# A change to a kernel

A Trainium2 kernel in Tile for eight cores. Each change is traced through the code before it is run; then its result is given, and at the end why.

## The inputs

From the reference program:

~~~python
kernel_name = 'mk_decoder_postln_d1_seqx_r4_445c36'
~~~

The reference program's inputs, by name, type and shape, before any split over the cores:

~~~text
x: bfloat16 [4, 512, 512]
ctx_1024: bfloat16 [4, 512, 256]
L0_attn_log_decay: bfloat16 [16]
L0_attn_Wq: bfloat16 [512, 512]
L0_attn_Wk: bfloat16 [512, 512]
L0_attn_Wv: bfloat16 [512, 512]
L0_attn_Wo: bfloat16 [512, 512]
L0_attn_Wg1: bfloat16 [512, 32]
L0_attn_Wg2: bfloat16 [32, 512]
L0_attn_norm_w: bfloat16 [512]
L0_xattn_Wq: bfloat16 [128, 256]
L0_xattn_bq: bfloat16 [128]
L0_xattn_Wk: bfloat16 [128, 256]
L0_xattn_bk: bfloat16 [128]
L0_ffn_gate_w: bfloat16 [512, 1536]
L0_ffn_up_w: bfloat16 [512, 1536]
L0_ffn_down_w: bfloat16 [1536, 512]
L0_ffn_gate_scale: bfloat16 [1536]
L0_ffn_up_scale: bfloat16 [1536]
L0_ffn_down_scale: bfloat16 [512]
~~~

## The kernel

This version passes the check below.

~~~python
import numpy as np
from concourse import bass, mybir
BF = mybir.dt.bfloat16
F32 = mybir.dt.float32
I16 = mybir.dt.int16
ACT = mybir.ActivationFunctionType
ALU = mybir.AluOpType
AX = mybir.AxisListType
ET = mybir.EngineType
GROUPS = [list(range(8))]
EPS = 1e-5
def input_shard_spec():
    b = ("core_a", "core_b")
    return {
        "x": (b, "hbm", None),
        "ctx_1024": (b, None, None),
        "L0_ffn_gate_w": (b, "hbm"),
        "L0_ffn_up_w": (b, "hbm"),
        "L0_ffn_down_w": (b, "hbm"),
        "L0_ffn_down_scale": ("hbm",),
        "L0_ffn_gate_scale": ("hbm",),
        "L0_ffn_up_scale": (b,),
    }
def _constants():
    p = np.arange(128)
    hm = ((p[:, None] // 32) == np.arange(4)[None, :]).astype(np.float32)
    c = np.zeros((128, 168), np.float32)
    c[:, 0:4] = hm / 128.0
    c[:, 32:36] = hm
    c[:, 37] = 1.0
    c[:, 40:168] = 0.5 * ((p[:, None] % 32) == (p[None, :] // 32))
    return c
def kernel(tc, ins, outs):
    nc = tc.nc
    out = outs[0]
    import ml_dtypes
    cb_np = _constants()
    cb_dram = nc.inline_tensor(cb_np.astype(ml_dtypes.bfloat16), name="consts_bf")
    with tc.sbuf_pool(name="sb", bufs=1) as sb, tc.sbuf_pool(name="wk", bufs=3) as wk, tc.psum_pool(
        name="ps", bufs=7
    ) as psp, tc.psum_pool(name="pw", bufs=1) as pwp:
        W1 = [sb.tile([128, 8, 768], BF, name=f"W1{i}") for i in range(2)]
        W2 = sb.tile([128, 8, 768], BF, name="W2")
        rS = sb.tile([128, 8, 128], BF, name="rS")
        every = [sb.tile([128, 8, 256], BF, name=f"every{j}") for j in range(4)]
        with tc.collective(
            replica_groups=GROUPS, shared_outs=[rS[:], W1[0][:], W1[1][:], W2[:], *[e[:] for e in every]], sems=8
        ) as cc, tc.manual_schedule(engines={ET.PE, ET.Activation, ET.DVE, ET.Pool}):
            _body(tc, ins, out, sb, wk, psp, pwp, cc, W1, W2, rS, every, cb_dram)
def _body(tc, ins, out, sb, wk, psp, pwp, cc, W1, W2, rS, every, cb_dram):
    nc = tc.nc
    sp, act, pool, dve, pe = nc.sync, nc.scalar, nc.gpsimd, nc.vector, nc.tensor
    def ps(shape, dt=F32):
        return psp.tile(shape, dt, tag="ps", name="ps")
    def bcast(dst, src, k):
        inc = cc.remote_dma_broadcast_einops(dst[:], src, remote_sem=cc.sems[k], repeat="R p f -> S p R f")
        cc.wait_inc(cc.sems[k], inc, acquire=[dst[:]])
    def t_(shape, name, dt=BF):
        return sb.tile(shape, dt, name=name)
    ctx = t_([128, 4, 256], "ctx")
    xwq = t_([128, 256], "xwq")
    xwk = t_([128, 256], "xwk")
    bq = t_([128, 1], "bq")
    bk = t_([128, 1], "bk")
    cb = t_([128, 168], "cb")
    xa = t_([128, 2, 512], "xa")
    wq = t_([128, 4, 512], "wq")
    wkk = t_([128, 4, 512], "wkk")
    wv = t_([128, 4, 512], "wv")
    wo = t_([128, 4, 512], "wo")
    wg1 = t_([128, 4, 32], "wg1")
    wg2 = t_([32, 512], "wg2")
    nw = t_([128, 128], "nw")
    ldb = t_([128, 16], "ldb")
    fw1 = t_([128, 1536], "fw1")
    fw2 = t_([128, 3, 256], "fw2")
    us = t_([128, 3], "us")
    us32 = t_([128, 3], "us32", F32)
    gs = t_([128, 768], "gs")
    qg = t_([128, 768], "qg")
    fs2 = t_([128, 256], "fs2")
    def kt(w):
        return w[:, :].rearrange("(k p) e -> p k e", p=128)
    ld = ins["L0_attn_log_decay"]
    sp.dma_start(out=xa[:], in_=ins["x"][0].rearrange("(t p) d -> p t d", p=128))
    act.dma_start(out=ldb[:], in_=ld[None, :].broadcast_to([128, 16]))
    act.preload_act_table_set("natural_log_exp_and_others")
    sp.dma_start(out=wkk[:, 0:2, :], in_=kt(ins["L0_attn_Wk"])[:, 0:2, :])
    sp.dma_start(out=wkk[:, 2:4, :], in_=kt(ins["L0_attn_Wk"])[:, 2:4, :])
    sp.dma_start(out=cb[:], in_=cb_dram[:, :])
    sp.dma_start(out=wg1[:], in_=kt(ins["L0_attn_Wg1"]))
    sp.dma_start(out=wv[:], in_=kt(ins["L0_attn_Wv"]))
    sp.dma_start(out=wg2[:], in_=ins["L0_attn_Wg2"][:, :])
    sp.dma_start(out=wq[:], in_=kt(ins["L0_attn_Wq"]))
    sp.dma_start(out=ctx[:], in_=ins["ctx_1024"][0].rearrange("(t p) c -> p t c", p=128))
    sp.dma_start(out=xwq[:], in_=ins["L0_xattn_Wq"][:, :])
    sp.dma_start(out=xwk[:], in_=ins["L0_xattn_Wk"][:, :])
    sp.dma_start(out=bq[:], in_=ins["L0_xattn_bq"][:].unsqueeze(1))
    sp.dma_start(out=bk[:], in_=ins["L0_xattn_bk"][:].unsqueeze(1))
    sp.dma_start(out=fw1[:, 0:768], in_=ins["L0_ffn_gate_w"][:, :])
    sp.dma_start(out=gs[:], in_=ins["L0_ffn_gate_scale"][None, :].broadcast_to([128, 768]))
    sp.dma_start(out=fw1[:, 768:1536], in_=ins["L0_ffn_up_w"][:, :])
    sp.dma_start(
        out=nw[:], in_=ins["L0_attn_norm_w"][:].rearrange("(e c) -> e c", e=4).unsqueeze(1).broadcast_to([4, 32, 128])
    )
    sp.dma_start(out=wo[:], in_=kt(ins["L0_attn_Wo"]))
    sp.dma_start(out=fw2[:], in_=ins["L0_ffn_down_w"][:, :].rearrange("(t p) o -> p t o", p=128))
    sp.dma_start(out=us[:], in_=ins["L0_ffn_up_scale"][:].rearrange("(t p) -> p t", p=128))
    sp.dma_start(out=fs2[:], in_=ins["L0_ffn_down_scale"][None, :].broadcast_to([128, 256]))
    ident = t_([128, 128], "ident")
    hmask = cb[:, 32:36]
    wu = t_([128, 512], "wu")
    epsc = t_([128, 1], "epsc", F32)
    ones = t_([128, 1], "ones")
    mhalf = t_([128, 1], "mhalf", F32)
    dve.memset(wu[:], 0.0)
    dve.memset(epsc[:], EPS)
    dve.memset(ones[:], 1.0)
    dve.memset(mhalf[:], -0.5)
    pw = pwp.tile([128, 512], F32, name="pw")
    for _ in range(5):
        pe.matmul(pw[:], lhsT=wu[:, 0:128], rhs=wu[:], start=True, stop=True)
    def warm(n):
        for _ in range(n):
            pe.matmul(pw[:], lhsT=wu[:, 0:128], rhs=wu[:], start=True, stop=True)
    diff = t_([128, 128], "diff", F32)
    kidx = t_([128, 1], "kidx", F32)
    qidx = t_([128, 128], "qidx", F32)
    pool.iota(diff[:], [[1, 128]], base=0, channel_multiplier=-1, allow_small_or_imprecise_dtypes=True)
    dve.tensor_scalar(ident[:], diff[:], 0.0, None, ALU.is_equal)
    dve.tensor_scalar(diff[:], diff[:], 0.0, None, ALU.max)
    pool.iota(kidx[:], [[0, 1]], base=127, channel_multiplier=-1, allow_small_or_imprecise_dtypes=True)
    pool.iota(qidx[:], [[1, 128]], base=1, channel_multiplier=0, allow_small_or_imprecise_dtypes=True)
    dmat = t_([128, 4, 4, 128], "dmat")
    prod = t_([128, 4, 4, 128], "prod", F32)
    ldb32 = t_([128, 16], "ldb32", F32)
    lm = t_([128, 4, 4], "lm", F32)
    ldp32 = t_([128, 4], "ldp32", F32)
    kd = t_([128, 16], "kd", F32)
    cdec = t_([128, 4], "cdec", F32)
    qdec = t_([128, 4, 128], "qdec")
    qprod = t_([128, 4, 128], "qprod", F32)
    def ld_lane():
        dve.tensor_tensor(
            lm[:], ldb32[:].rearrange("p (e h) -> p e h", h=4), hmask.unsqueeze(1).broadcast_to([128, 4, 4]), ALU.mult
        )
        dve.tensor_reduce(ldp32[:], lm[:], AX.X, ALU.add)
    def q_prod(eng):
        eng.tensor_tensor(
            qprod[:], qidx[:].unsqueeze(1).broadcast_to([128, 4, 128]),
            ldp32[:].unsqueeze(2).broadcast_to([128, 4, 128]), ALU.mult,
        )
    ldh = ldb32[:].rearrange("p (e h) -> p h e", h=4)
    def decay_prod(i, eng):
        eng.tensor_tensor(
            prod[:, i, :, :], diff[:].unsqueeze(1).broadcast_to([128, 4, 128]),
            ldh[:, i, :].unsqueeze(2).broadcast_to([128, 4, 128]), ALU.mult,
        )
    def decay_exp(i):
        act.activation(dmat[:, i, :, :], prod[:, i, :, :], ACT.Exp)
    def decay_mask(i):
        pool.affine_select(
            dmat[:, i, :, :], dmat[:, i, :, :], pattern=[[0, 4], [1, 128]], compare_op=ALU.is_ge, fill=0.0, base=0,
            channel_multiplier=-1,
        )
    xT = t_([128, 4, 256], "xT")
    ktok = t_([128, 2, 512], "ktok")
    v = t_([128, 2, 512], "v")
    kd_t = t_([128, 2, 512], "kd_t")
    kT = t_([128, 4, 256], "kT")
    qT = t_([128, 4, 256], "qT")
    def transpose4(src):
        p1 = ps([128, 4, 128], BF)
        for k in range(4):
            pe.transpose(p1[:, k, :], src(k), ident[:])
        return p1
    def evac(eng, dst, src):
        if eng is act:
            act.activation(dst, src, ACT.Copy)
        else:
            dve.tensor_copy(dst, src)
    def square(eng, dst, src):
        if eng is act:
            act.activation(dst, src, ACT.Square)
        else:
            eng.tensor_tensor(dst, src, src, ALU.mult)
    P = {}
    def scores4(j):
        scores(j)
    def x_tr(t):
        P["x", t] = transpose4(lambda k: xa[:, t, k * 128 : (k + 1) * 128])
    def x_ev(t, eng):
        evac(eng, xT[:, :, t * 128 : (t + 1) * 128], P["x", t][:])
    def k_tr(t):
        P["kt", t] = transpose4(lambda k: ktok[:, t, k * 128 : (k + 1) * 128])
    def kt_ev(t, eng):
        evac(eng, kT[:, :, t * 128 : (t + 1) * 128], P["kt", t][:])
    def v_proj(t):
        p1 = P["v", t] = ps([128, 512])
        for k in range(4):
            pe.matmul(p1[:], lhsT=xT[:, k, t * 128 : (t + 1) * 128], rhs=wv[:, k, :], start=k == 0, stop=k == 3)
    def v_silu(t):
        act.activation(v[:, t, :], P["v", t][:], ACT.Silu)
    def k_proj(k2):
        if k2 == 0:
            for t in range(2):
                P["k", t] = ps([128, 512])
        for t in range(2):
            for k in (2 * k2, 2 * k2 + 1):
                pe.matmul(
                    P["k", t][:], lhsT=xT[:, k, t * 128 : (t + 1) * 128], rhs=wkk[:, k, :], start=k == 0, stop=k == 3
                )
    def k_silu(t):
        act.activation(ktok[:, t, :], P["k", t][:], ACT.Silu)
    def k_decay(t, eng):
        eng.tensor_tensor(
            kd_t[:, t, :].rearrange("p (h d) -> p h d", h=16),
            ktok[:, t, :].rearrange("p (h d) -> p h d", h=16),
            kd[:].unsqueeze(2).broadcast_to([128, 16, 32]),
            ALU.mult,
        )
    s0c = t_([128, 4, 32], "s0c", F32)
    snd32 = t_([128, 4, 32], "snd32", F32)
    snd = t_([128, 4, 32], "snd")
    def state():
        pS = P["S"] = ps([128, 2, 4, 32])
        for t in range(2):
            for et in range(4):
                for hh in range(4):
                    e = slice((et * 4 + hh) * 32, (et * 4 + hh) * 32 + 32)
                    pe.matmul(
                        pS[32 * hh : 32 * hh + 32, t, et, :], lhsT=kd_t[:, t, e], rhs=v[:, t, e], start=True, stop=True
                    )
    def s_mix():
        pS = P["S"]
        dve.tensor_tensor(snd32[:], pS[:, 0, :, :], cdec[:].unsqueeze(2).broadcast_to([128, 4, 32]), ALU.mult)
        dve.tensor_tensor(snd[:], snd32[:], pS[:, 1, :, :], ALU.add)
    def s_send():
        bcast(rS, snd[:].rearrange("p e d -> p (e d)"), 0)
    def s_own():
        act.activation(s0c[:], P["S"][:, 0, :, :], ACT.Copy)
    def q_proj(j):
        p1 = P["q", j] = ps([128, 4, 128])
        for et in range(4):
            for k in range(4):
                pe.matmul(
                    p1[:, et, :], lhsT=wq[:, k, et * 128 : (et + 1) * 128], rhs=xT[:, k, j * 128 : (j + 1) * 128],
                    start=k == 0, stop=k == 3,
                )
    def q_silu(j):
        act.activation(qT[:, :, j * 128 : (j + 1) * 128], P["q", j][:], ACT.Silu)
    qd = t_([128, 4, 2, 128], "qd")
    def q_decay(j, eng):
        eng.tensor_tensor(qd[:, :, j, :], qT[:, :, j * 128 : (j + 1) * 128], qdec[:], ALU.mult)
    sc = [t_([128, 4, 4, 128], f"sc{j}") for j in range(2)]
    pb = {}
    def scores(j, hhs=range(4)):
        cs = slice(j * 128, (j + 1) * 128)
        for hh in hhs:
            pb[j, hh] = ps([128, 4, 128])
        for et in range(4):
            for hh in hhs:
                r = slice(32 * hh, 32 * hh + 32)
                pe.matmul(pb[j, hh][:, et, :], lhsT=kT[r, et, cs], rhs=qT[r, et, cs], start=True, stop=True)
    raws = {}
    def decay_raw(j, hh):
        raws[j, hh] = wk.tile([128, 4, 128], BF, name="raw", bufs=4)
        act.activation(raws[j, hh][:], pb[j, hh][:], ACT.Copy)
    def decay_pool(j, hh):
        pool.tensor_tensor(sc[j][:, hh, :, :], raws[j, hh][:], dmat[:, hh, :, :], ALU.mult)
    def decayed(j, hh):
        dve.tensor_tensor(sc[j][:, hh, :, :], pb[j, hh][:], dmat[:, hh, :, :], ALU.mult)
    qw1 = t_([128, 1536], "qw1")
    qw2 = t_([128, 768], "qw2")
    qw2s = t_([128, 3, 256], "qw2s")
    def quant_step(dst, src):
        b = wk.tile([128, 768], BF, name="qb", bufs=3)
        dve.tensor_scalar(b[:].bitcast(I16), src.bitcast(I16), 0x7F80, 0x0040, ALU.bitwise_and, ALU.bitwise_or)
        dve.tensor_scalar(b[:], b[:], 1.5 * 2.0**-6, 16.0, ALU.max, ALU.mult)
        g = wk.tile([128, 768], BF, name="qg", bufs=3)
        return b, g
    qup = {}
    f2 = fw2[:].rearrange("p t o -> p (t o)")
    wsrc = [fw1[:, 0:768], fw1[:, 768:1536], f2]
    wdst = [qw1[:, 0:768], qw1[:, 768:1536], qw2[:]]
    def quant_a(i):
        qup[i] = quant_step(None, wsrc[i])
    def quant_b(i, eng):
        b, g = qup[i]
        eng.tensor_tensor(g[:], wsrc[i], b[:], ALU.add)
    def quant_c(i, eng):
        b, g = qup[i]
        eng.tensor_tensor(wdst[i], g[:], b[:], ALU.subtract)
    def quant_d():
        dve.tensor_copy(us32[:], us[:])
        for t in range(3):
            dve.scalar_tensor_tensor(
                qw2s[:, t, :], qw2[:, t * 256 : (t + 1) * 256], us32[:, t : t + 1], fs2[:], ALU.mult, ALU.mult
            )
    def quant_g(eng):
        eng.tensor_tensor(qg[:], qw1[:, 0:768], gs[:], ALU.mult)
    def w_send(i):
        bcast((W1[0], W1[1], W2)[i], (qg[:], wdst[1], qw2s[:].rearrange("p t o -> p (t o)"))[i], 1 + i)
    ctxT = t_([128, 2, 512], "ctxT")
    xwT = t_([128, 4, 128], "xwT")
    bq32 = t_([128, 2], "bq32", F32)
    qk = [t_([128, 512], f"xqk{i}") for i in range(2)]
    att = t_([128, 4, 512], "att")
    asum = t_([128, 4], "asum", F32)
    amax = t_([128, 4], "amax", F32)
    arec = t_([128, 4], "arec", F32)
    attT = t_([128, 4, 512], "attT")
    def ctx_tr(c2):
        P["c", c2] = transpose4(lambda t: ctx[:, t, c2 * 128 : (c2 + 1) * 128])
    def ctx_ev(c2, eng):
        evac(eng, ctxT[:, c2, :], P["c", c2][:].rearrange("p a b -> p (a b)"))
    def xw_tr():
        P["xw"] = transpose4(lambda j: (xwq, xwk)[j // 2][:, (j % 2) * 128 : (j % 2) * 128 + 128])
    def xw_ev(eng):
        evac(eng, xwT[:], P["xw"][:])
    def xqk(i):
        p1 = P["xqk", i] = ps([128, 512])
        for c2 in range(2):
            pe.matmul(p1[:], lhsT=xwT[:, i * 2 + c2, :], rhs=ctxT[:, c2, :], start=c2 == 0, stop=c2 == 1)
    def xqk_ev(i, eng):
        if eng is act:
            act.activation(qk[i][:], P["xqk", i][:], ACT.Identity, bias=bq32[:, i : i + 1])
        else:
            dve.tensor_scalar(qk[i][:], P["xqk", i][:], bq32[:, i : i + 1], None, ALU.add)
    def energy(t):
        p1 = ps([128, 512])
        pe.matmul(p1[:], lhsT=qk[0][:, t * 128 : (t + 1) * 128], rhs=qk[1][:], start=True, stop=True)
        pe_[t] = p1
    def energy_max(t):
        dve.tensor_reduce(amax[:, t : t + 1], pe_[t][:], AX.X, ALU.max, negate=True)
    pe_ = {}
    def energy_exp(t):
        act.activation(att[:, t, :], pe_[t][:], ACT.Exp, bias=amax[:, t : t + 1], accum_out=asum[:, t : t + 1])
    dg = t_([128, 4, 128], "dg")
    def att_norm(t):
        dve.reciprocal(arec[:, t : t + 1], asum[:, t : t + 1])
        dve.tensor_scalar(dg[:, t, :], ident[:], arec[:, t : t + 1], None, ALU.mult)
    def att_tr(t):
        if t == 0:
            for n in range(4):
                pa[n] = ps([128, 4, 128])
        for n in range(4):
            pe.matmul(
                pa[n][:, t, :], lhsT=att[:, t, n * 128 : (n + 1) * 128], rhs=dg[:, t, :], start=True, stop=t != n
            )
            if t == n:
                pe.matmul(pa[n][:, t, :], lhsT=ident[:], rhs=ident[:], start=False, stop=True)
    pa = {}
    def att_ev(n, eng):
        evac(eng, attT[:, n, :], pa[n][:].rearrange("p a b -> p (a b)"))
    g1 = t_([32, 256], "g1")
    gt = t_([128, 4, 256], "gt")
    def gate1(j):
        p1 = P["g1", j] = ps([128, 512])
        for k in range(4):
            pe.matmul(
                p1[0:32, 0:128], lhsT=wg1[:, k, :], rhs=xT[:, k, j * 128 : (j + 1) * 128], start=k == 0, stop=k == 3
            )
    def g1_ev(j, eng):
        evac(eng, g1[:, j * 128 : (j + 1) * 128], P["g1", j][0:32, 0:128])
    def gate2(j):
        p1 = P["g2", j] = ps([128, 4, 128])
        for et in range(4):
            pe.matmul(
                p1[:, et, :], lhsT=wg2[:, et * 128 : (et + 1) * 128], rhs=g1[:, j * 128 : (j + 1) * 128], start=True,
                stop=True,
            )
    def g_tanh(j):
        act.activation(gt[:, :, j * 128 : (j + 1) * 128], P["g2", j][:], ACT.Tanh, scale=0.5)
    pv = nc.gpsimd.partition_id()
    rv = rS[:, bass.ds((pv // 2) * 2, 1), :].rearrange("p o (t e) -> p (o t) e", t=4)
    fl = cb[:, bass.ds(36 + pv % 2, 1)]
    flag = t_([128, 1], "flag")
    Sc = [t_([128, 4, 32], f"Sc{j}") for j in range(2)]
    s1a = t_([128, 4, 32], "s1a", F32)
    def state_flags():
        pool.tensor_copy(flag[:], fl)
    def state0():
        pool.tensor_tensor(Sc[0][:], rv, flag[:].unsqueeze(1).broadcast_to([128, 4, 32]), ALU.mult)
    def state1():
        pool.tensor_tensor(s1a[:], Sc[0][:], cdec[:].unsqueeze(2).broadcast_to([128, 4, 32]), ALU.mult)
        pool.tensor_tensor(Sc[1][:], s1a[:], s0c[:], ALU.add)
    def flags():
        dve.tensor_copy(bq32[:, 0:1], bq[:])
        dve.tensor_copy(bq32[:, 1:2], bk[:])
    exn = t_([128, 128], "exn")
    exw = t_([128, 4, 128], "exw")
    def ex_scale(eng):
        eng.tensor_tensor(exn[:], nw[:], cb[:, 40:168], ALU.mult)
        eng.tensor_tensor(
            exw[:], exn[:].unsqueeze(1).broadcast_to([128, 4, 128]), hmask.unsqueeze(2).broadcast_to([128, 4, 128]),
            ALU.mult,
        )
    onT = t_([128, 4, 256], "onT")
    uT = t_([128, 4, 256], "uT")
    x2T = t_([128, 4, 256], "x2T")
    po, pm, og, osq, rst = {}, {}, {}, {}, {}
    def intra(j):
        po[j] = ps([128, 4, 128])
        for et in range(4):
            for hh in range(4):
                h = et * 4 + hh
                pe.matmul(
                    po[j][32 * hh : 32 * hh + 32, et, :], lhsT=v[:, j, h * 32 : h * 32 + 32], rhs=sc[j][:, hh, et, :],
                    start=et == 0, stop=False, skip_group_check=True,
                )
    def inter(j):
        for et in range(4):
            for hh in range(4):
                r = slice(32 * hh, 32 * hh + 32)
                pe.matmul(
                    po[j][r, et, :], lhsT=Sc[j][r, et, :], rhs=qd[r, et, j, :], start=False, stop=True,
                    skip_group_check=True,
                )
    def gated(j):
        cs = slice(j * 128, (j + 1) * 128)
        og[j] = wk.tile([128, 4, 128], BF, name="og")
        dve.scalar_tensor_tensor(og[j][:], gt[:, :, cs], 1.0, po[j][:], ALU.add, ALU.mult)
    def o_sq(j, eng):
        osq[j] = wk.tile([128, 4, 128], BF, name="osq")
        square(eng, osq[j][:], og[j][:])
    def rms(j):
        pm[j] = ps([128, 512])
        for et in range(4):
            r = slice(32 * et, 32 * et + 32)
            pe.matmul(pm[j][r, 0:128], lhsT=cb[:, 0:32], rhs=osq[j][:, et, :], start=True, stop=True)
    def rms_act(j):
        lnv = wk.tile([128, 128], F32, name="lnv")
        act.activation(lnv[:], pm[j][:, 0:128], ACT.Ln, bias=epsc[:])
        rst[j] = wk.tile([128, 128], BF, name="rst")
        act.activation(rst[j][:], lnv[:], ACT.Exp, scale=-0.5)
    def onorm(j):
        pr = ps([128, 4, 128])
        for et in range(4):
            pe.matmul(pr[:, et, :], lhsT=exw[:, et, :], rhs=rst[j][:], start=True, stop=True)
        prs[j] = pr
    prs = {}
    def onorm_ev(j):
        cs = slice(j * 128, (j + 1) * 128)
        dve.tensor_tensor(onT[:, :, cs], og[j][:], prs[j][:], ALU.mult)
    u2 = {}
    pus = {}
    def oproj_x(j):
        cs = slice(j * 128, (j + 1) * 128)
        pus[j] = ps([128, 4, 128])
        for dt in range(4):
            pe.matmul(
                pus[j][:, dt, :], lhsT=ident[:], rhs=xT[:, dt, cs], start=dt == 0, stop=False, skip_group_check=True
            )
    def oproj(j):
        cs = slice(j * 128, (j + 1) * 128)
        for dt in range(4):
            for et in range(4):
                pe.matmul(
                    pus[j][:, dt, :], lhsT=wo[:, et, dt * 128 : (dt + 1) * 128], rhs=onT[:, et, cs],
                    start=False, stop=et == 3, skip_group_check=True,
                )
    def u_ev(j):
        cs = slice(j * 128, (j + 1) * 128)
        act.activation(uT[:, :, cs], pus[j][:], ACT.Copy)
    def u_sq(j, eng):
        cs = slice(j * 128, (j + 1) * 128)
        u2[j] = wk.tile([128, 4, 128], BF, name="u2")
        square(eng, u2[j][:], uT[:, :, cs])
    st, mv, ve, rs, nm = {}, {}, {}, {}, {}
    def ln_stat(key, i, pz):
        if i == 0:
            st[key] = wk.tile([128, 2, 6], F32, name="st")
        dve.bn_stats(st[key][:, i, :], pz[i][:, 0:256])
    def ln_var(key, j):
        mv[key] = wk.tile([128, 2], F32, name="mv")
        dve.bn_aggr(mv[key][:], st[key][:])
        ve[key] = wk.tile([128, 1], F32, name="ve")
        o, var = ve[key][:], mv[key][:, 1:2]
        if key[0] == "z":
            dve.scalar_tensor_tensor(o, vus[j][:], EPS / 512, var, ALU.mult, ALU.add)
        else:
            dve.tensor_scalar(o, var, EPS, None, ALU.add)
    def ln_rs(key, on_act):
        rs[key] = wk.tile([128, 1], F32, name="rs")
        if on_act:
            ln = wk.tile([128, 1], F32, name="ln")
            act.activation(ln[:], ve[key][:], ACT.Ln)
            act.activation(rs[key][:], ln[:], ACT.Exp, scale=-0.5)
        else:
            pool.tensor_tensor(rs[key][:], ve[key][:], mhalf[:], ALU.pow)
    def ln_nm(key):
        nm[key] = wk.tile([128, 1], F32, name="nm")
        dve.scalar_tensor_tensor(nm[key][:], mv[key][:, 0:1], -1.0, rs[key][:], ALU.mult, ALU.mult)
    def ln_ap(key, i, pz, dst, eng):
        if eng is act:
            act.activation(dst[i][:], pz[i][:, 0:256], ACT.Identity, bias=nm[key][:], scale=rs[key][:])
        else:
            dve.tensor_scalar(dst[i][:], pz[i][:, 0:256], mv[key][:, 0:1], rs[key][:], ALU.subtract, ALU.mult)
    x2 = {}
    pst, pz = {}, {}
    def zstat(j):
        cs = slice(j * 128, (j + 1) * 128)
        pst[j] = ps([128, 2])
        for n in range(4):
            pe.matmul(pst[j][:, 0:1], lhsT=uT[:, n, cs], rhs=ones[:], start=n == 0, stop=n == 3)
        for n in range(4):
            pe.matmul(pst[j][:, 1:2], lhsT=u2[j][:, n, :], rhs=ones[:], start=n == 0, stop=n == 3)
    def zmix(j, i):
        cs = slice(j * 128, (j + 1) * 128)
        if i == 0:
            pz[j] = []
        pz[j].append(ps([128, 512]))
        for n in range(4):
            pe.matmul(
                pz[j][i][:, 0:256], lhsT=uT[:, n, cs], rhs=attT[:, n, 256 * i : 256 * i + 256], start=n == 0, stop=n == 3
            )
    vus = {}
    def zvar(j):
        s1, s2 = pst[j][:, 0:1], pst[j][:, 1:2]
        m2 = wk.tile([128, 1], F32, name="m2")
        dve.tensor_scalar(m2[:], s1, s1, -1.0 / 512, ALU.mult, ALU.mult)
        vu = wk.tile([128, 1], F32, name="vu")
        dve.scalar_tensor_tensor(vu[:], s2, 512 * EPS, m2[:], ALU.add, ALU.add)
        vus[j] = vu
    def x2_ap(j, i, eng):
        if i == 0:
            x2[j] = [wk.tile([128, 256], BF, name=f"x2{h}") for h in range(2)]
        ln_ap(("z", j), i, pz[j], x2[j], eng)
    def x2_tr(j):
        P["x2", j] = transpose4(lambda k: x2[j][k // 2][:, (k % 2) * 128 : (k % 2) * 128 + 128])
    def x2_ev(j, eng):
        evac(eng, x2T[:, :, j * 128 : (j + 1) * 128], P["x2", j][:])
    ov = out[:, :, :].rearrange("b (h c p) d -> c p (b h) d", h=2, c=2)
    fT = [t_([128, 12, 128], f"fT{j}") for j in range(2)]
    pgu = {}
    def ffn_mm(j, grp, which):
        cs = slice(j * 128, (j + 1) * 128)
        p1 = ps([128, 4, 128])
        for i4 in range(4):
            it = grp * 4 + i4
            off = (it % 6) * 128
            for k in range(4):
                pe.matmul(
                    p1[:, i4, :], lhsT=W1[which][:, 2 * k + it // 6, off : off + 128], rhs=x2T[:, k, cs],
                    start=k == 0, stop=k == 3,
                )
        pgu[j, grp, which] = p1
    sgs = {}
    def ffn_sg(j, grp):
        sgs[j, grp] = wk.tile([128, 4, 128], BF, name="sg")
        act.activation(sgs[j, grp][:], pgu[j, grp, 0][:], ACT.Silu)
    def ffn_f(j, grp):
        dve.tensor_tensor(fT[j][:, grp * 4 : grp * 4 + 4, :], pgu[j, grp, 1][:], sgs[j, grp][:], ALU.mult)
    py = {0: [], 1: []}
    def ffn_down(j, i, part):
        cs = slice(j * 128, (j + 1) * 128)
        if part == 0:
            py[j].append(ps([128, 512]))
            for k in range(2):
                pe.matmul(
                    py[j][i][:, k * 128 : (k + 1) * 128], lhsT=x2T[:, 2 * i + k, cs], rhs=ident[:], start=k == 0,
                    stop=False, skip_group_check=True,
                )
        for it in (range(8), range(8, 12))[part]:
            a, t = it // 3, it % 3
            pe.matmul(
                py[j][i][:, 0:256], lhsT=fT[j][:, it, :], rhs=W2[:, 2 * a + i, t * 256 : (t + 1) * 256],
                start=False, stop=it == 11, skip_group_check=True,
            )
    yt = {}
    def y_ap(j, i, eng):
        if i == 0:
            yt[j] = [wk.tile([128, 256], BF, name=f"y{h}") for h in range(2)]
        ln_ap(("y", j), i, py[j], yt[j], eng)
    def y_send(j, i):
        bcast(every[2 * j + i], yt[j][i][:], 4 + 2 * j + i)
        sp.dma_start(out=ov[j][:, :, 256 * i : 256 * i + 256], in_=every[2 * j + i][:])
    x_tr(0)
    dve.tensor_copy(ldb32[:], ldb[:])
    act.activation(kd[:], ldb[:], ACT.Exp, scale=kidx[:])
    decay_prod(1, dve)
    decay_prod(3, pool)
    x_tr(1)
    x_ev(0, act)
    decay_prod(0, dve)
    decay_exp(1)
    decay_prod(2, pool)
    x_ev(1, dve)
    decay_exp(3)
    ld_lane()
    warm(1)
    k_proj(0)
    decay_exp(0)
    q_prod(dve)
    decay_mask(3)
    decay_exp(2)
    decay_mask(1)
    k_proj(1)
    act.activation(cdec[:], ldp32[:], ACT.Exp, scale=128.0)
    act.activation(qdec[:], qprod[:], ACT.Exp)
    decay_mask(2)
    v_proj(1)
    act.preload_act_table_set("silu_and_others")
    state_flags()
    decay_mask(0)
    gate1(1)
    v_proj(0)
    g1_ev(1, dve)
    k_silu(1)
    k_silu(0)
    gate2(1)
    k_decay(1, pool)
    v_silu(0)
    ctx_tr(0)
    k_decay(0, dve)
    xw_tr()
    v_silu(1)
    k_tr(0)
    xw_ev(dve)
    ctx_ev(0, act)
    state()
    kt_ev(0, dve)
    g_tanh(1)
    gate1(0)
    s_mix()
    q_proj(0)
    g1_ev(0, act)
    s_own()
    flags()
    quant_a(1)
    s_send()
    gate2(0)
    q_silu(0)
    ex_scale(dve)
    k_tr(1)
    ctx_tr(1)
    g_tanh(0)
    q_decay(0, pool)
    scores4(0)
    kt_ev(1, dve)
    ctx_ev(1, act)
    q_proj(1)
    decayed(0, 3)
    decay_raw(0, 2)
    state0()
    decayed(0, 1)
    xqk(1)
    decay_pool(0, 2)
    q_silu(1)
    decayed(0, 0)
    xqk(0)
    xqk_ev(1, act)
    quant_a(0)
    scores4(1)
    state1()
    xqk_ev(0, act)
    intra(0)
    decayed(1, 2)
    inter(0)
    decay_raw(1, 0)
    quant_b(0, pool)
    energy(1)
    gated(0)
    energy(0)
    act.preload_act_table_set("natural_log_exp_and_others")
    energy(3)
    energy_max(1)
    energy_max(0)
    decay_pool(1, 0)
    decay_raw(1, 1)
    o_sq(0, dve)
    energy_exp(0)
    warm(3)
    energy(2)
    energy_max(3)
    rms(0)
    decay_pool(1, 1)
    rms_act(0)
    energy_max(2)
    energy_exp(3)
    att_norm(0)
    q_decay(1, pool)
    decayed(1, 3)
    energy_exp(2)
    att_norm(3)
    warm(4)
    intra(1)
    energy_exp(1)
    quant_c(0, pool)
    att_norm(2)
    inter(1)
    onorm(0)
    gated(1)
    att_tr(0)
    att_tr(2)
    att_norm(1)
    att_tr(3)
    o_sq(1, act)
    onorm_ev(0)
    quant_g(pool)
    att_tr(1)
    rms(1)
    oproj_x(0)
    att_ev(1, act)
    att_ev(2, dve)
    oproj(0)
    rms_act(1)
    att_ev(3, dve)
    w_send(0)
    att_ev(0, dve)
    onorm(1)
    u_ev(0)
    onorm_ev(1)
    oproj_x(1)
    u_sq(0, act)
    zmix(0, 0)
    quant_b(1, dve)
    zstat(0)
    ln_stat(("z", 0), 0, pz[0])
    zmix(0, 1)
    quant_c(1, pool)
    zvar(0)
    oproj(1)
    ln_stat(("z", 0), 1, pz[0])
    ln_var(("z", 0), 0)
    quant_a(2)
    ln_rs(("z", 0), False)
    u_ev(1)
    w_send(1)
    act.preload_act_table_set("silu_and_others")
    quant_b(2, pool)
    ln_nm(("z", 0))
    warm(1)
    zmix(1, 0)
    x2_ap(0, 0, dve)
    x2_ap(0, 1, dve)
    zmix(1, 1)
    ln_stat(("z", 1), 0, pz[1])
    x2_tr(0)
    u_sq(1, dve)
    x2_ev(0, act)
    ln_stat(("z", 1), 1, pz[1])
    zstat(1)
    quant_c(2, dve)
    ffn_mm(0, 0, 0)
    zvar(1)
    ln_var(("z", 1), 1)
    quant_d()
    ffn_mm(0, 1, 0)
    ln_rs(("z", 1), False)
    ffn_sg(0, 0)
    ln_nm(("z", 1))
    ffn_mm(0, 2, 0)
    x2_ap(1, 0, dve)
    w_send(2)
    ffn_sg(0, 1)
    x2_ap(1, 1, dve)
    x2_tr(1)
    ffn_sg(0, 2)
    ffn_mm(0, 0, 1)
    x2_ev(1, act)
    ffn_mm(1, 1, 0)
    ffn_f(0, 0)
    ffn_mm(0, 1, 1)
    ffn_sg(1, 1)
    ffn_mm(1, 1, 1)
    ffn_f(0, 1)
    ffn_mm(0, 2, 1)
    ffn_f(1, 1)
    ffn_down(0, 0, 0)
    ffn_f(0, 2)
    ffn_down(0, 0, 1)
    ffn_down(0, 1, 0)
    ln_stat(("y", 0), 0, py[0])
    ffn_down(0, 1, 1)
    ffn_mm(1, 0, 1)
    ln_stat(("y", 0), 1, py[0])
    ln_var(("y", 0), 0)
    ffn_mm(1, 0, 0)
    ln_rs(("y", 0), False)
    ln_nm(("y", 0))
    y_ap(0, 0, dve)
    ffn_mm(1, 2, 0)
    y_ap(0, 1, act)
    ffn_sg(1, 0)
    y_send(0, 0)
    y_send(0, 1)
    ffn_mm(1, 2, 1)
    ffn_f(1, 0)
    ffn_sg(1, 2)
    act.preload_act_table_set("natural_log_exp_and_others")
    ffn_down(1, 0, 0)
    ffn_f(1, 2)
    ffn_down(1, 0, 1)
    ffn_down(1, 1, 0)
    ln_stat(("y", 1), 0, py[1])
    ffn_down(1, 1, 1)
    ln_stat(("y", 1), 1, py[1])
    ln_var(("y", 1), 1)
    ln_rs(("y", 1), True)
    ln_nm(("y", 1))
    y_ap(1, 0, dve)
    y_ap(1, 1, act)
    y_send(1, 0)
    y_send(1, 1)
~~~

## The check

Each version is built for the chip and then run in the instruction-level simulator with its race detector on. The run must end, and the outputs must be finite and agree with the reference within bounds. A version can fail by a data race, a semaphore race, a deadlock, NaN or inf, wrong values, a read of memory that it has not written, or a refusal by the build. The simulator fills memory that was never written with NaN and refuses most reads of bytes that still belong to an earlier tile. Tile gives a tile its slot at its first write; tiles of one tag take their slots in the order in which the code first writes them, while other ready work may be reordered; a deadlock over slots is found when the kernel is built. The race detector takes semaphore waits and drains, with what follows from them, as order. Queue order serves between TensorE's matmuls and transposes, except in the row-tile case below; on another engine it does not order a compute instruction's write after an earlier compute instruction's read, whatever the distance. It also counts as data races, when nothing orders them, two engines on one PSUM bank and 32-partition quadrant, reads included; two matmuls from different row tiles of one tiling mode into one bank and quadrant; and two Pool instructions in which different Q7 cores both read or both write the same 16 partitions, the cores being counted from each operand's start partition. A wait on an engine's compute instruction covers its earlier compute instructions. Most reads of SBUF or PSUM bytes last written under another tensor's name are refused, padding included.

## Change 1, to the kernel above

~~~diff
--- before.py
+++ after.py
@@ -1,5 +1,6 @@
 import numpy as np
 from concourse import bass, mybir
+from concourse.libnrt import CoreAddress, get_dma_mask_from_physical, logical_to_physical_core_id
 BF = mybir.dt.bfloat16
 F32 = mybir.dt.float32
 I16 = mybir.dt.int16
@@ -576,6 +577,23 @@
     def y_send(j, i):
         bcast(every[2 * j + i], yt[j][i][:], 4 + 2 * j + i)
         sp.dma_start(out=ov[j][:, :, 256 * i : 256 * i + 256], in_=every[2 * j + i][:])
+    def y_send_last():
+        n_inc = {}
+        for arm in tc.SwitchCoreId([ET.Pool], n=512):
+            rank = arm.logical % 8
+            phys = logical_to_physical_core_id(arm.logical - rank, arm.node_id_4)
+            to = CoreAddress.from_physical(phys)
+            mask = get_dma_mask_from_physical(int(arm) % 128, phys)
+            n_inc.setdefault((arm.node_id_4, arm.logical - rank), []).append(bin(mask).count("1"))
+            for i in range(2):
+                cc.remote_dma(
+                    every[2 + i][:, rank, :], yt[1][i][:], remote_sem=cc.sems[6 + i], pid=to.pnc, routing_id=to.rid,
+                    dma_engine_mask=mask,
+                )
+        print({tuple(sorted(x)) for x in n_inc.values()})
+        for i in range(2):
+            cc.wait_inc(cc.sems[6 + i], 128, acquire=[every[2 + i][:]])
+            sp.dma_start(out=ov[1][:, :, 256 * i : 256 * i + 256], in_=every[2 + i][:])
     x_tr(0)
     dve.tensor_copy(ldb32[:], ldb[:])
     act.activation(kd[:], ldb[:], ACT.Exp, scale=kidx[:])
@@ -802,5 +820,4 @@
     ln_nm(("y", 1))
     y_ap(1, 0, dve)
     y_ap(1, 1, act)
-    y_send(1, 0)
-    y_send(1, 1)
+    y_send_last()
~~~

### Trace

1. The diff, in order.
 - Hunk 1 imports `CoreAddress`, `get_dma_mask_from_physical` and `logical_to_physical_core_id`. No memory is touched.
 - Hunk 2 adds `y_send_last()`. It opens a `tc.SwitchCoreId([ET.Pool], n=512)` and issues two `cc.remote_dma` calls per arm, from `yt[1][0]` and `yt[1][1]` into `every[2]` and `every[3]` at index `rank`, with `cc.sems[6]` and `cc.sems[7]`. It prints a set of bit counts. After the switch come two `cc.wait_inc(..., 128, ...)` and two output DMAs on `sp`.
 - Hunk 3 replaces `y_send(1, 0)` and `y_send(1, 1)` with `y_send_last()`. No PSUM bank and no pool tag changes.

2. What was removed. `y_send(1, i)` calls `bcast(every[2 + i], yt[1][i][:], 6 + i)`. That runs `cc.remote_dma_broadcast_einops(dst[:], src, remote_sem=cc.sems[k], repeat="R p f -> S p R f")` and then `cc.wait_inc(cc.sems[k], inc, acquire=[dst[:]])`. In the pattern, R is the sending rank and S the receiving rank, so each sender's [128, 256] tile lands at index R on every receiver S. All eight cores receive eight slices in each of `every[2]` and `every[3]`. The wait count `inc` came from the call itself, and every core's own `cc.sems[6]` and `cc.sems[7]` rose to it.

3. Shapes and indices of the new sends. `every[j]` is `[128, 8, 256]`, so `every[2 + i][:, rank, :]` is [128, 256] for rank 0 to 7. `yt[1][i]` is [128, 256] BF, so both shape and dtype match. With i = 0 the destination is `every[2]` and the semaphore is `sems[6]`; with i = 1 they are `every[3]` and `sems[7]`. Semaphores 0 to 5 are used by `rS`, the three weight sends and `every[0]`, `every[1]`, and `sems=8` allows index 7. Nothing else uses 6 or 7, so no other increment can meet these waits.

4. Is the source written before the send? `y_ap(1, 0, dve)` writes `yt[1][0]` through `dve.tensor_scalar`, and `y_ap(1, 1, act)` writes `yt[1][1]` through `act.activation`. Both stand before `y_send_last()`. The sends name the same tiles, and Tile tracks tile accesses to place semaphores. How that tracking carries into the arms of a `SwitchCoreId` is not visible in the printed lines. The read is legal for a DMA, since the source is SBUF. No ordering fault is shown.

5. Who is the destination? Each arm computes `rank = arm.logical % 8` and `phys = logical_to_physical_core_id(arm.logical - rank, arm.node_id_4)`.
 - `arm.logical` = 0: rank 0, so the argument is 0.
 - `arm.logical` = 1: rank 1, argument 1 - 1 = 0.
 - A middle trip, 4: rank 4, argument 0.
 - Last of the first group, 7: rank 7, argument 0.
 - First of the next eight, 8: rank 0, argument 8; for 15, rank 7, argument 8.

 Every member of a group of eight therefore names the group's first core. `to.pnc` and `to.rid` come from that `phys`, and they are what `pid=` and `routing_id=` receive. There is no loop over receivers inside the arm: `for i in range(2)` runs over the two halves of the output only.

6. Slices on the first core. Ranks 0 to 7 write indices 0 to 7, which are disjoint, so `every[2]` on rank 0 is filled by eight DMAs, and so is `every[3]`. No two writes overlap. The pattern is a gather to rank 0, where the earlier code was an exchange among all eight.

7. Semaphore count on rank 0. The wait is for 128. The Trainium skill states that an ordinary DMA's full completion is worth 16, and 8 × 16 = 128 would agree. The `print` gathers `bin(mask).count("1")`, which suggests that a remote DMA's increment could depend on its mask. What `cc.remote_dma` adds for a given mask is not printed. On rank 0, then, 128 is plausible and cannot be confirmed. The `print` itself runs while the kernel is being built and alters no instruction.

8. Semaphore count on ranks 1 to 7. The code after the switch is outside any arm: `for i in range(2):` then `cc.wait_inc(cc.sems[6 + i], 128, acquire=[every[2 + i][:]])`. It is the same for every core. Could another line raise `sems[6]` on rank 1? The old `bcast` with k = 6 is gone, because `y_send(1, 0)` was removed. The first half's `y_send(0, i)` uses 4 + 0 and 4 + 1. The weight sends use 1, 2 and 3, and `s_send` uses 0. The only increments of 6 and 7 are the `remote_sem` of step 5, and their receiver is rank 0. By the printed lines, semaphores 6 and 7 on ranks 1 to 7 stay at 0 while 128 is awaited.

9. Might the waits be harmless on those cores? Each guards `sp.dma_start(out=ov[1][...], in_=every[2 + i][:])`, whose source was named in `acquire`. No condition on rank encloses the wait or the store. Seven of the eight cores therefore stop at the first wait. If the store went ahead without its wait, it would read `every[2]`, which nothing writes on those cores; the wait is met first, so that read is not reached.

10. Remaining places. `every[2]` and `every[3]` are in `shared_outs`, so they are legal remote targets. The `SwitchCoreId` names Pool, which is among the manually scheduled engines; whether the builder accepts a switch there, or checks a hard-coded 128 against the sends, is not shown. Pool issues a DMA from SBUF to SBUF, which involves no PSUM. At the call, `ln_rs(("y", 1), True)` puts its work on ScalarE, and no Pool compute follows the sends, since `y_send_last()` is the last call.

11. Weighing. On every schedule, ranks 1 to 7 wait for increments that are sent only to rank 0. That is certain from the printed lines, and it precedes any question of values. Less certain are a refusal by the builder over the switch or the count, and a count on rank 0 other than 128, which would also end in a hang. The forecast is a hang at `cc.wait_inc(cc.sems[6], 128, ...)` on the cores that are not first in their group.

Verdict before the run: it deadlocks (chance of passing: 9 in 100).

### Result

The version deadlocked.

~~~text
concourse.bass_interp.DeadlockException: Deadlock detected!
 Core 5 deadlocked waiting for Sem97 (barrier_Pool_Activation_PE_DVE_SP_release), sem=0 is_ge 1 in instruction I-4055
 Core 5 deadlocked waiting for Sem97 (barrier_Pool_Activation_PE_DVE_SP_release), sem=0 is_ge 1 in instruction I-4057
~~~

## Why change 1 failed

Another version passed the same check. Against the failing version:

~~~diff
--- before.py
+++ after.py
@@ -578,22 +578,27 @@
         bcast(every[2 * j + i], yt[j][i][:], 4 + 2 * j + i)
         sp.dma_start(out=ov[j][:, :, 256 * i : 256 * i + 256], in_=every[2 * j + i][:])
     def y_send_last():
-        n_inc = {}
-        for arm in tc.SwitchCoreId([ET.Pool], n=512):
+        def to_rank0(arm):
+            first = arm.logical - arm.logical % 8
+            phys = logical_to_physical_core_id(first, arm.node_id_4)
+            return CoreAddress.from_physical(phys), phys
+        for arm in tc.SwitchCoreId([ET.Pool, ET.SP], n=512):
             rank = arm.logical % 8
-            phys = logical_to_physical_core_id(arm.logical - rank, arm.node_id_4)
-            to = CoreAddress.from_physical(phys)
+            to, phys = to_rank0(arm)
             mask = get_dma_mask_from_physical(int(arm) % 128, phys)
-            n_inc.setdefault((arm.node_id_4, arm.logical - rank), []).append(bin(mask).count("1"))
             for i in range(2):
                 cc.remote_dma(
                     every[2 + i][:, rank, :], yt[1][i][:], remote_sem=cc.sems[6 + i], pid=to.pnc, routing_id=to.rid,
                     dma_engine_mask=mask,
                 )
-        print({tuple(sorted(x)) for x in n_inc.values()})
-        for i in range(2):
-            cc.wait_inc(cc.sems[6 + i], 128, acquire=[every[2 + i][:]])
-            sp.dma_start(out=ov[1][:, :, 256 * i : 256 * i + 256], in_=every[2 + i][:])
+            if rank == 0:
+                n_inc = 0
+                for r in range(8):
+                    src = logical_to_physical_core_id(arm.logical + r, arm.node_id_4)
+                    n_inc += bin(get_dma_mask_from_physical(src, phys)).count("1")
+                for i in range(2):
+                    cc.wait_inc(cc.sems[6 + i], n_inc, acquire=[every[2 + i][:]])
+                    sp.dma_start(out=ov[1][:, :, 256 * i : 256 * i + 256], in_=every[2 + i][:])
     x_tr(0)
     dve.tensor_copy(ldb32[:], ldb[:])
     act.activation(kd[:], ldb[:], ACT.Exp, scale=kidx[:])
~~~

The eight sends all go to one core. In each arm `phys = logical_to_physical_core_id(arm.logical - rank, arm.node_id_4)` names the first core of the group, and `remote_sem=cc.sems[6 + i]` rises there only. Yet `cc.wait_inc(cc.sems[6 + i], 128, acquire=[every[2 + i][:]])` stands after the switch, so every core announces 128. On ranks 1 to 7 both semaphores stay at 0.

By the tools' rules `wait_inc` itself holds nothing. The `sp.dma_start` that reads `every[2]` waits for the count, and the end of the kernel waits for every announced count. SP likely never reaches the closing barrier, so core 5, rank 5, sees `barrier_Pool_Activation_PE_DVE_SP_release` at 0. The message names the barrier, not the unmet semaphore.

The repair puts wait and store under `if rank == 0:`, with `ET.SP` added to the switch, and takes the count from the masks. This cures the hang; other cores no longer store that half, which the check accepts. Whether 128 was right on rank 0 is not shown.

The old `bcast` was safe because each core received from all eight. A chip would hang too: the Trainium skill's page on debugging hangs lists unsatisfiable semaphore waits as a usual cause.

The trace in hindsight. Steps 5 and 8 decided it: one receiver, eight waiters. Step 9 is false in "Seven of the eight cores therefore stop at the first wait": by default `cc.wait_inc` executes nothing, and the first blocked instruction is the `sp.dma_start` reading `every[2]`. Step 11 repeats it with "a hang at `cc.wait_inc(cc.sems[6], 128, ...)`". Step 11 also says that any count on rank 0 other than 128 would hang; only a smaller one would, while a larger one could let the store start before all slices had landed. The other numbers recount correctly: semaphores 0 to 5 taken, 6 and 7 free, slices 0 to 7.

The result settles the builder doubt of step 10: the switch was built and simulated. It does not settle the 128 of step 7, left open on unprinted mask counts; the passing version sums the masks instead of using that constant.

To carry over. When an all-to-all broadcast becomes a gather to one core, check for each receive count which cores are actually sent increments, and that the count and its dependent reads are announced on those cores only.
